# Interleave the Q/K projections and their evacuations with the first attention score units, on TensorE, ScalarE and VectorE

A Trainium2 kernel in raw Bass, reviewed for correctness before it was run.

## The reference

~~~python
import numpy as np
import jax
import jax.numpy as jnp
def _softmax(x, axis=-1):
    return jax.nn.softmax(x, axis=axis)
def _gelu(x):
    return jax.nn.gelu(x, approximate=True)
def _silu(x):
    return jax.nn.silu(x)
def _sigmoid(x):
    return jax.nn.sigmoid(x)
def _layernorm(x, axis=-1, eps=1e-05):
    m = jnp.mean(x, axis=axis, keepdims=True)
    v = jnp.var(x, axis=axis, keepdims=True)
    return (x - m) / jnp.sqrt(v + eps)
def _scatter_add(tgt, idx, src, axis=0):
    return tgt.at[idx].add(src)
def _segment_sum(src, seg, n):
    return jax.ops.segment_sum(src, seg, n)
kernel_name = 'mk_vit_tower_postln_d1_tok_img512_r4_fbab72'
def setup_inputs(seed: int=0):
    np.random.seed(seed)
    _w = jnp.asarray
    def _rec_inputs():
        import jax
        import jax.numpy as jnp
        _rk = jax.random.key(seed)
        x = 7.57192e-06 + 1.00007 * jax.random.normal(jax.random.fold_in(_rk, 1), (64, 84, 84, 3), jnp.float32)
        return x
    x = _rec_inputs()
    def _L0_tok_setup():
        import jax, jax.numpy as jnp
        import numpy as np
        B, H, W, C = (64, 224, 224, 3)
        P, D = (16, 128)
        LN_EPS = 0.001
        def _shift4(x):
            pad = lambda a, spec: jnp.pad(a, spec)
            right = pad(x[:, :, :-1, :], ((0, 0), (0, 0), (1, 0), (0, 0)))
            left = pad(x[:, :, 1:, :], ((0, 0), (0, 0), (0, 1), (0, 0)))
            down = pad(x[:, :-1, :, :], ((0, 0), (1, 0), (0, 0), (0, 0)))
            up = pad(x[:, 1:, :, :], ((0, 0), (0, 1), (0, 0), (0, 0)))
            return [right, left, down, up]
        key = jax.random.key(seed)
        k0, k1, k2 = jax.random.split(key, 3)
        x = jax.random.normal(k0, (B, H, W, C), jnp.float32)
        conv_w = jax.random.normal(k1, (P, P, 5 * C, D), jnp.float32) * 0.02
        conv_b = jnp.zeros((D,), jnp.float32)
        gamma = jnp.ones((D,), jnp.float32)
        beta = jnp.zeros((D,), jnp.float32)
        dense_w = jax.random.normal(k2, (D, D), jnp.float32) * 0.02
        dense_b = jnp.zeros((D,), jnp.float32)
        return {'x': x, 'conv_w': conv_w, 'conv_b': conv_b, 'gamma': gamma, 'beta': beta, 'dense_w': dense_w, 'dense_b': dense_b}
    _L0_tok_all = _L0_tok_setup()
    _L0_tok_in = {k: v for k, v in _L0_tok_all.items() if k in ('conv_w', 'conv_b', 'gamma', 'beta', 'dense_w', 'dense_b')}
    del _L0_tok_all
    def _L0_attn_setup():
        import jax, jax.numpy as jnp
        import numpy as np
        B, S, D = (2, 512, 128)
        H = 8
        G = 4
        LAMBDA_INIT = 0.2
        EPS = 1e-05
        key = jax.random.key(seed)
        ks = jax.random.split(key, 16)
        n = jax.random.normal
        return {'x': n(ks[0], (B, S, D), jnp.float32), 'K1_w': n(ks[1], (D, D), jnp.float32) * 0.02, 'K1_b': n(ks[2], (D,), jnp.float32) * 0.02, 'Q1_w': n(ks[3], (D, D), jnp.float32) * 0.02, 'K2_w': n(ks[4], (D, D), jnp.float32) * 0.02, 'K2_b': n(ks[5], (D,), jnp.float32) * 0.02, 'Q2_w': n(ks[6], (D, D), jnp.float32) * 0.02, 'V_w': n(ks[7], (D, D), jnp.float32) * 0.02, 'lambda_q1': n(ks[8], (H, 1), jnp.float32), 'lambda_k1': n(ks[9], (H, 1), jnp.float32), 'lambda_q2': n(ks[10], (H, 1), jnp.float32), 'lambda_k2': n(ks[11], (H, 1), jnp.float32), 'gn_w': jnp.ones((D,), jnp.float32), 'gn_b': jnp.zeros((D,), jnp.float32), 'out_w': n(ks[12], (D, D), jnp.float32) * 0.02, 'out_b': n(ks[13], (D,), jnp.float32) * 0.02}
    _L0_attn_all = _L0_attn_setup()
    _L0_attn_in = {k: v for k, v in _L0_attn_all.items() if k in ('K1_w', 'K1_b', 'Q1_w', 'K2_w', 'K2_b', 'Q2_w', 'V_w', 'lambda_q1', 'lambda_k1', 'lambda_q2', 'lambda_k2', 'gn_w', 'gn_b', 'out_w', 'out_b')}
    del _L0_attn_all
    def _L0_ffn_setup():
        import jax, jax.numpy as jnp
        import numpy as np
        B, S, D, F, E = (8, 1024, 128, 512, 8)
        INIT_LAMBDA = 0.2
        LN_EPS = 1e-05
        LN_MERGE = 0.03
        key = jax.random.key(seed)
        ks = jax.random.split(key, 12)
        n = lambda k, shp, s=1.0: jax.random.normal(k, shp, dtype=jnp.float32) * s
        return {'hidden_states': n(ks[0], (B, S, D)), 'gfc1_w': n(ks[1], (D, D), 0.01), 'gfc1_b': jnp.zeros((D,), jnp.float32), 'gfc2_w': n(ks[2], (E, D), 0.01), 'gfc2_b': jnp.full((E,), INIT_LAMBDA, dtype=jnp.float32), 'W1': n(ks[3], (F, D), 0.02), 'b1': jnp.zeros((F,), jnp.float32), 'W2': n(ks[4], (D, F), 0.02), 'b2': jnp.zeros((D,), jnp.float32), 'ln_g': jnp.ones((D,), jnp.float32), 'ln_b': jnp.zeros((D,), jnp.float32), 'tv_W1': n(ks[5], (E, F, D), 0.02), 'tv_b1': n(ks[6], (E, F), 0.02), 'tv_W2': n(ks[7], (E, D, F), 0.02), 'tv_b2': n(ks[8], (E, D), 0.02), 'tv_ln_g': n(ks[9], (E, D), 0.02), 'tv_ln_b': n(ks[10], (E, D), 0.02)}
    _L0_ffn_all = _L0_ffn_setup()
    _L0_ffn_in = {k: v for k, v in _L0_ffn_all.items() if k in ('gfc1_w', 'gfc1_b', 'gfc2_w', 'gfc2_b', 'W1', 'b1', 'W2', 'b2', 'ln_g', 'ln_b', 'tv_W1', 'tv_b1', 'tv_W2', 'tv_b2', 'tv_ln_g', 'tv_ln_b')}
    del _L0_ffn_all
    return {'x': x, 'L0_tok_conv_w': _L0_tok_in['conv_w'], 'L0_tok_conv_b': _L0_tok_in['conv_b'], 'L0_tok_gamma': _L0_tok_in['gamma'], 'L0_tok_beta': _L0_tok_in['beta'], 'L0_tok_dense_w': _L0_tok_in['dense_w'], 'L0_tok_dense_b': _L0_tok_in['dense_b'], 'L0_attn_K1_w': _L0_attn_in['K1_w'], 'L0_attn_K1_b': _L0_attn_in['K1_b'], 'L0_attn_Q1_w': _L0_attn_in['Q1_w'], 'L0_attn_K2_w': _L0_attn_in['K2_w'], 'L0_attn_K2_b': _L0_attn_in['K2_b'], 'L0_attn_Q2_w': _L0_attn_in['Q2_w'], 'L0_attn_V_w': _L0_attn_in['V_w'], 'L0_attn_lambda_q1': _L0_attn_in['lambda_q1'], 'L0_attn_lambda_k1': _L0_attn_in['lambda_k1'], 'L0_attn_lambda_q2': _L0_attn_in['lambda_q2'], 'L0_attn_lambda_k2': _L0_attn_in['lambda_k2'], 'L0_attn_gn_w': _L0_attn_in['gn_w'], 'L0_attn_gn_b': _L0_attn_in['gn_b'], 'L0_attn_out_w': _L0_attn_in['out_w'], 'L0_attn_out_b': _L0_attn_in['out_b'], 'L0_ffn_gfc1_w': _L0_ffn_in['gfc1_w'], 'L0_ffn_gfc1_b': _L0_ffn_in['gfc1_b'], 'L0_ffn_gfc2_w': _L0_ffn_in['gfc2_w'], 'L0_ffn_gfc2_b': _L0_ffn_in['gfc2_b'], 'L0_ffn_W1': _L0_ffn_in['W1'], 'L0_ffn_b1': _L0_ffn_in['b1'], 'L0_ffn_W2': _L0_ffn_in['W2'], 'L0_ffn_b2': _L0_ffn_in['b2'], 'L0_ffn_ln_g': _L0_ffn_in['ln_g'], 'L0_ffn_ln_b': _L0_ffn_in['ln_b'], 'L0_ffn_tv_W1': _L0_ffn_in['tv_W1'], 'L0_ffn_tv_b1': _L0_ffn_in['tv_b1'], 'L0_ffn_tv_W2': _L0_ffn_in['tv_W2'], 'L0_ffn_tv_b2': _L0_ffn_in['tv_b2'], 'L0_ffn_tv_ln_g': _L0_ffn_in['tv_ln_g'], 'L0_ffn_tv_ln_b': _L0_ffn_in['tv_ln_b']}
def reference(x, L0_tok_conv_w, L0_tok_conv_b, L0_tok_gamma, L0_tok_beta, L0_tok_dense_w, L0_tok_dense_b, L0_attn_K1_w, L0_attn_K1_b, L0_attn_Q1_w, L0_attn_K2_w, L0_attn_K2_b, L0_attn_Q2_w, L0_attn_V_w, L0_attn_lambda_q1, L0_attn_lambda_k1, L0_attn_lambda_q2, L0_attn_lambda_k2, L0_attn_gn_w, L0_attn_gn_b, L0_attn_out_w, L0_attn_out_b, L0_ffn_gfc1_w, L0_ffn_gfc1_b, L0_ffn_gfc2_w, L0_ffn_gfc2_b, L0_ffn_W1, L0_ffn_b1, L0_ffn_W2, L0_ffn_b2, L0_ffn_ln_g, L0_ffn_ln_b, L0_ffn_tv_W1, L0_ffn_tv_b1, L0_ffn_tv_W2, L0_ffn_tv_b2, L0_ffn_tv_ln_g, L0_ffn_tv_ln_b):
    import jax
    import jax.numpy as jnp
    def _L0_tok_ref(x, conv_w, conv_b, gamma, beta, dense_w, dense_b):
        import jax, jax.numpy as jnp
        import numpy as np
        B, H, W, C = (64, 224, 224, 3)
        P, D = (16, 128)
        LN_EPS = 0.001
        def _shift4(x):
            pad = lambda a, spec: jnp.pad(a, spec)
            right = pad(x[:, :, :-1, :], ((0, 0), (0, 0), (1, 0), (0, 0)))
            left = pad(x[:, :, 1:, :], ((0, 0), (0, 0), (0, 1), (0, 0)))
            down = pad(x[:, :-1, :, :], ((0, 0), (1, 0), (0, 0), (0, 0)))
            up = pad(x[:, 1:, :, :], ((0, 0), (0, 1), (0, 0), (0, 0)))
            return [right, left, down, up]
        xs = jnp.concatenate([x, *_shift4(x)], axis=-1)
        y = jax.lax.conv_general_dilated(xs, conv_w, window_strides=(P, P), padding='VALID', dimension_numbers=('NHWC', 'HWIO', 'NHWC')) + conv_b
        y = y.reshape(y.shape[0], -1, D)
        mu = jnp.mean(y, axis=-1, keepdims=True)
        var = jnp.mean(jnp.square(y - mu), axis=-1, keepdims=True)
        y = (y - mu) * jax.lax.rsqrt(var + LN_EPS) * gamma + beta
        return y @ dense_w + dense_b
    def _L0_attn_ref(x, K1_w, K1_b, Q1_w, K2_w, K2_b, Q2_w, V_w, lambda_q1, lambda_k1, lambda_q2, lambda_k2, gn_w, gn_b, out_w, out_b):
        import jax, jax.numpy as jnp
        import numpy as np
        B, S, D = (2, 512, 128)
        H = 8
        G = 4
        LAMBDA_INIT = 0.2
        EPS = 1e-05
        b, s, d = x.shape
        hd = d // H
        def heads(t):
            return t.reshape(b, s, H, hd).transpose(0, 2, 1, 3)
        q1 = heads(x @ Q1_w.T)
        k1 = heads(x @ K1_w.T + K1_b)
        q2 = heads(x @ Q2_w.T)
        k2 = heads(x @ K2_w.T + K2_b)
        v = heads(x @ V_w.T)
        scale = hd ** 0.5
        a1 = jax.nn.softmax(jnp.einsum('bhqd,bhkd->bhqk', q1, k1) / scale, axis=-1)
        a2 = jax.nn.softmax(jnp.einsum('bhqd,bhkd->bhqk', q2, k2) / scale, axis=-1)
        lam = jnp.exp(lambda_q1 * lambda_k1) - jnp.exp(lambda_q2 * lambda_k2) + LAMBDA_INIT
        attn = a1 - lam.reshape(1, H, 1, 1) * a2
        o = jnp.einsum('bhqk,bhkd->bhqd', attn, v)
        o = o.transpose(0, 2, 1, 3).reshape(b, s, d)
        xc = o.transpose(0, 2, 1).reshape(b, G, d // G, s)
        mu = xc.mean(axis=(2, 3), keepdims=True)
        var = xc.var(axis=(2, 3), keepdims=True)
        xn = ((xc - mu) * jax.lax.rsqrt(var + EPS)).reshape(b, d, s)
        xn = xn * gn_w[None, :, None] + gn_b[None, :, None]
        y = xn.transpose(0, 2, 1) @ out_w.T + out_b
        return y
    def _L0_ffn_ref(hidden_states, gfc1_w, gfc1_b, gfc2_w, gfc2_b, W1, b1, W2, b2, ln_g, ln_b, tv_W1, tv_b1, tv_W2, tv_b2, tv_ln_g, tv_ln_b):
        import jax, jax.numpy as jnp
        import numpy as np
        B, S, D, F, E = (8, 1024, 128, 512, 8)
        INIT_LAMBDA = 0.2
        LN_EPS = 1e-05
        LN_MERGE = 0.03
        x = hidden_states
        gh = jax.nn.relu(jnp.einsum('bsd,hd->bsh', x, gfc1_w) + gfc1_b)
        g = (jnp.einsum('bsh,eh->bse', gh, gfc2_w) + gfc2_b).mean(axis=1)
        W1m = W1 + jnp.einsum('be,efd->bfd', g, tv_W1)
        b1m = b1 + g @ tv_b1
        W2m = W2 + jnp.einsum('be,edf->bdf', g, tv_W2)
        b2m = b2 + g @ tv_b2
        lng = ln_g + LN_MERGE * (tv_ln_g - ln_g).sum(axis=0)
        lnb = ln_b + LN_MERGE * (tv_ln_b - ln_b).sum(axis=0)
        h = jax.nn.relu(jnp.einsum('bsd,bfd->bsf', x, W1m) + b1m[:, None, :])
        out = jnp.einsum('bsf,bdf->bsd', h, W2m) + b2m[:, None, :]
        res = x + out
        mu = res.mean(axis=-1, keepdims=True)
        var = res.var(axis=-1, keepdims=True)
        return (res - mu) * jax.lax.rsqrt(var + LN_EPS) * lng + lnb
    h = _L0_tok_ref(x, L0_tok_conv_w, L0_tok_conv_b, L0_tok_gamma, L0_tok_beta, L0_tok_dense_w, L0_tok_dense_b)
    h = _layernorm(h + _L0_attn_ref(h, L0_attn_K1_w, L0_attn_K1_b, L0_attn_Q1_w, L0_attn_K2_w, L0_attn_K2_b, L0_attn_Q2_w, L0_attn_V_w, L0_attn_lambda_q1, L0_attn_lambda_k1, L0_attn_lambda_q2, L0_attn_lambda_k2, L0_attn_gn_w, L0_attn_gn_b, L0_attn_out_w, L0_attn_out_b), axis=-1)
    h = _layernorm(h + _L0_ffn_ref(h, L0_ffn_gfc1_w, L0_ffn_gfc1_b, L0_ffn_gfc2_w, L0_ffn_gfc2_b, L0_ffn_W1, L0_ffn_b1, L0_ffn_W2, L0_ffn_b2, L0_ffn_ln_g, L0_ffn_ln_b, L0_ffn_tv_W1, L0_ffn_tv_b1, L0_ffn_tv_W2, L0_ffn_tv_b2, L0_ffn_tv_ln_g, L0_ffn_tv_ln_b), axis=-1)
    return h
_drawn_inputs = setup_inputs
def setup_inputs(seed=0):
    import zlib
    import numpy as np
    out = dict(_drawn_inputs(seed))
    spreads = {'L0_tok_conv_b': (0.0, 0.1),
     'L0_tok_gamma': (1.0, 0.2),
     'L0_tok_beta': (0.0, 0.1),
     'L0_tok_dense_b': (0.0, 0.1),
     'L0_attn_gn_w': (1.0, 0.2),
     'L0_attn_gn_b': (0.0, 0.1),
     'L0_ffn_gfc1_b': (0.0, 0.8),
     'L0_ffn_gfc2_b': (0.20000000298023224, 0.6),
     'L0_ffn_b1': (0.0, 0.532),
     'L0_ffn_b2': (0.0, 0.278),
     'L0_ffn_ln_g': (1.0, 0.2),
     'L0_ffn_ln_b': (0.0, 0.1)}
    factors = {'L0_attn_K1_w': 8.0,
     'L0_attn_K1_b': 64.0,
     'L0_attn_Q1_w': 8.0,
     'L0_attn_K2_w': 8.0,
     'L0_attn_K2_b': 64.0,
     'L0_attn_Q2_w': 8.0,
     'L0_ffn_gfc1_w': 8.0,
     'L0_ffn_gfc2_w': 8.0,
     'L0_ffn_tv_W1': 3.266,
     'L0_ffn_tv_b1': 8.0,
     'L0_ffn_tv_W2': 2.738,
     'L0_ffn_tv_b2': 8.0,
     'L0_ffn_tv_ln_g': 53.188,
     'L0_ffn_tv_ln_b': 58.314}
    for name, (base, spread) in spreads.items():
        noise = np.random.default_rng([zlib.crc32(name.encode()), seed]).standard_normal(out[name].shape)
        drawn = base * np.exp(spread * noise) if base else spread * noise
        out[name] = jnp.asarray(drawn.astype(out[name].dtype))
    for name, factor in factors.items():
        out[name] = (out[name] * factor).astype(out[name].dtype)
    return out
~~~

## The kernel before

This version passed the check below.

Parts that the change does not touch are left out, as marked.

~~~python
import concourse.bass as bass
from concourse import mybir
from contextlib import ExitStack
P = 128
NI, NS = 64, 25
NTOK = NI * NS
D, H, HD = 128, 8, 16
F, NE = 512, 8
KT = 8
NP = KT // 2
NSH = 5
TM = 128
ST = 2 * TM
NSTEP = -(-NTOK // ST)
NTILE = -(-NTOK // TM)
NQ = 4
QI, QT = NI // NQ, NTOK // NQ
NG = NI // 4
NC = F // P
PAD = 8
TP = NTOK + PAD
NPS = NG // 2
LAG = 3
NU8 = NG // 2
UI = NI // NU8
UC = 2 * 2 * H * NS
UX = 2 * 2 * H
ES = 3
NJ = 2
SJ = P // NJ
TERMS = [(0, 0), (0, 1), (0, 2), (1, 0), (1, 1), (2, 0)]
RE = NE * NJ
RB = len(TERMS) * RE
R = RB + 3 * NJ
WROW = NC * SJ * P
NU = P // RE
HE, HB = WROW // NU // 2, NJ * WROW // P // 2
HS = HE + HB
NR = 4
NK = SJ // NR
KR = (NE + 1) * NJ
G0 = RB - RE
WSLOT = NK * P
_COLS = [("gamma", 1), ("beta", 1), ("ident", 128), ("dense_w", 128), ("dense_b", 1),
         ("q1", 128), ("k1", 128), ("q2", 128), ("k2", 128), ("v", 128), ("o", 128),
         ("gfc1", 128), ("gfc2", R), ("gpart", 3), ("k1_b", 1), ("k2_b", 1),
         ("gn_w", 1), ("gn_b", 1), ("out_b", 1), ("gfc1_b", 1), ("gate_b", 1), ("even", 1), ("odd", 1),
# ... lines 48 to 53 left out
NCONST = _at
NFIRST = COL["q1"][0]
# ... lines 56 to 58 left out
def build(nc, cst_d, wconv_d, xcol_d, tvw_d, sce_d, scb_d, out_d):
    f32 = mybir.dt.float32
    bf16 = mybir.dt.bfloat16
    ALU = mybir.AluOpType
    ACT = mybir.ActivationFunctionType
    AX = mybir.AxisListType
    ctx = ExitStack()
    with ctx:
        def sb(name, cols, rows=P, dt=f32):
            return ctx.enter_context(nc.sbuf_tensor(name, [rows, cols], dt))
        def sem(name):
            return ctx.enter_context(nc.semaphore(name))
# ... lines 71 to 76 left out
        t1 = sb("t1", NG * P)
        t2 = sb("t2", TP)
        t3 = sb("t3", TP)
        t4 = sb("t4", NG * P)
        t5 = sb("t5", NG * P)
        t6 = sb("t6", NG * P)
        PS = ctx.enter_context(nc.psum_tensor("PS", [P, 8, 512], f32))
# ... lines 84 to 99 left out
        E = take(ES * UC).rearrange("p (u c) -> p u c", u=ES)
        prob = take(2 * 4 * H * 32).rearrange("p (n r x k) -> p n r x k", n=2, r=4, x=8)
        probT = t6[:, 0:2 * 4 * H * 32].rearrange("p (n r x q) -> p n r x q", n=2, r=4, x=8)
        otmp = t5[:, NTOK:NTOK + QT].rearrange("p (i g q) -> p i g q", i=4, g=4)
        gns = t3[:, 0:4 * NI].rearrange("p (a b) -> p a b", a=4)
        wm = [arena[:, i * NI * P:(i + 1) * NI * P].rearrange("p (x b y) -> p b x y", x=NR * NQ, b=NI) for i in range(2)]
# ... lines 106 to 116 left out
        lamw = sb("lamw", UX)
        lprod = sb("lprod", 2 * H)
        lexp = sb("lexp", 2 * H)
        neglam = sb("neglam", 2 * H)
        kb = sb("kb", 4)
# ... lines 122 to 151 left out
        dense_done = sem("dense_done")
        h_ready = sem("h_ready")
        small_done = sem("small_done")
        obias_ready = sem("obias_ready")
# ... lines 156 to 158 left out
        probs_zeroed = sem("probs_zeroed")
        proj_done = [sem(f"proj_done{w}") for w in range(4)]
        proj_ready = [sem(f"proj_ready{w}") for w in range(4)]
        v_done = sem("v_done")
        v_ready = [sem("v_ready_act"), sem("v_ready_dve")]
        lprod_ready = sem("lprod_ready")
        lexp_ready = sem("lexp_ready")
        neglam_ready = sem("neglam_ready")
        lamw_ready = sem("lamw_ready")
# ... lines 168 to 218 left out
        ident = C("ident")
        steps_for = [-(-min(NTOK, QT * (c + 1)) // ST) for c in range(NQ)]
        bank2 = [0, 1, 2, 4, 5, 6, 7, 3]
        gbank = [bank2[2 * c] for c in range(NQ)]
        HT, HI = NTOK // 2, NI // 2
# ... lines 224 to 294 left out
        def _(pool):
            pool.memset(epsc[:, 0:1], 1e-3).then_inc(eps_set, 1)
            pool.memset(epsc[:, 1:2], 1e-5).then_inc(eps_set, 1)
            pool.memset(t2[:, NTOK:NTOK + PAD], 0.0).then_inc(pads_set, 1)
            pool.memset(lamw[:, :], 1.0).then_inc(eps_set, 1)
            pool.memset(t3[:, NTOK:TP], 0.0).then_inc(pads_set, 1)
            pool.memset(rowc[:, :], 0.0).then_inc(rowc_zeroed, 1)
            pool.wait_ge(cst_loaded, 16)
            for w, name in enumerate(("k1_b", "k2_b")):
                for m, mask in enumerate(("even", "odd")):
                    pool.tensor_tensor(kb[:, 2 * w + m:2 * w + m + 1], C(name), C(mask), ALU.mult).then_inc(kb_ready, 1)
            pool.wait_ge(conv_done, NSTEP)
# ... lines 307 to 337 left out
                               lnaff[:, D:2 * D].unsqueeze(1).to_broadcast([P, NG, D]), ALU.add).then_inc(x2b_ready, 1)
            pool.wait_ge(x2b_ready, 1)
            for s in range(NPS):
                pool.wait_ge(norm_done[2], 2 * (s + 1))
                c = slice(s * ST, (s + 1) * ST)
                v = t4[:, c].rearrange("p (t d) -> p t d", d=D)
                pool.tensor_tensor(v, v, lnaff[:, 0:D].unsqueeze(1).to_broadcast([P, 2, D]), ALU.mult).then_inc(aff_part, 1)
                pool.wait_ge(aff_part, s + 1)
                pool.tensor_tensor(t4[:, c], t4[:, c], t1[:, c], ALU.add).then_inc(aff_done, 1)
        @block.scalar
        def _(act):
            def ln_sd(L, s, eps):
                n, rows, nt, end = tiles(L, s)
                act.wait_ge(aggr_done[L], end)
                if L == 1 and s == 0:
                    act.wait_ge(root_warm, 1)
                v = mv[L][0:rows, :].rearrange("p (t x) -> p t x", x=2)[:, 2 * s:2 * s + nt, 1]
                act.activation(sd[L][0:rows, 2 * s:2 * s + nt], v, ACT.Sqrt, bias=epsc[0:rows, eps:eps + 1]).then_inc(sd_done[L], 1)
            act.wait_ge(eps_set, 2)
            act.activation(sd[1][:, 0:2], epsc[:, :], ACT.Sqrt).then_inc(root_warm, 1)
            def z_evac(s):
                n = step_tokens(s)[0]
                act.wait_ge(trans_done[0], s + 1)
                act.activation(t1[:, s * ST:s * ST + n], PS[:, s, 0:n], ACT.Identity, bias=C("beta"), scale=C("gamma")).then_inc(z_ready, 1)
            for s in range(NSTEP):
                ln_sd(0, s, 0)
                if s == 0:
                    act.wait_ge(first_loaded, 16)
                if s >= 2:
                    z_evac(s - 2)
            def h_evac(c):
                act.wait_ge(dense_done, c + 1)
                act.activation(t2[:, c * QT:(c + 1) * QT], PS[:, c, 0:QT], ACT.Identity, bias=C("dense_b")).then_inc(h_ready, 1)
            h_evac(0)
            z_evac(NSTEP - 2)
            h_evac(1)
            z_evac(NSTEP - 1)
            h_evac(2)
            h_evac(3)
            act.wait_ge(kb_ready, 4)
            for c in range(NQ):
                act.wait_ge(proj_done[0], c + 1)
                act.activation(qT[0][:, c * QT:(c + 1) * QT], PS[:, 4, 0:QT], ACT.Copy).then_inc(proj_ready[0], 1)
                act.wait_ge(proj_done[3], c + 1)
                src = PS[:, 7, 0:QT].rearrange("p (u k) -> p u k", u=2)
                for m, mask in enumerate(("even", "odd")):
                    act.activation(kX[:, 2 * c:2 * c + 2, 1, m, :], src, ACT.Identity,
                                   bias=kb[:, 2 + m:3 + m], scale=C(mask)).then_inc(proj_ready[3], 1)
            act.wait_ge(lprod_ready, 2)
            act.activation(lexp[:, :], lprod[:, :], ACT.Exp).then_inc(lexp_ready, 1)
            def v_evac(v):
                act.wait_ge(v_done, v + 1)
                act.activation(vtok[:, 4 * v:4 * v + 4, :], PS[:, 4 + v, :].rearrange("p (g c) -> p g c", g=4), ACT.Copy).then_inc(v_ready[0], 1)
            def o_part(k):
                h = k % 2
                act.wait_ge(pv_done, k + 1)
                if k >= 2:
                    act.wait_ge(o_ready, 2 * (k - 1))
                src = PS[:, 4 + 2 * h:6 + 2 * h, 0:4 * 2 * NS].rearrange("p i (g m q) -> p i g m q", g=4, m=2)[:, :, :, 0, :]
                act.activation(otmp[:, 2 * h:2 * h + 2], src, ACT.Copy, scale=C("even")).then_inc(otmp_done, 1)
            def group_square(hf):
                c = slice(hf * HT, (hf + 1) * HT)
                act.wait_ge(gcent_done, hf + 1)
                act.activation(t5[:, c], t4[:, c], ACT.Square).then_inc(gsq_done, 1)
            def group_sd(hf):
                act.wait_ge(gvar_done, hf + 1)
                act.activation(gns[:, 2, hf * HI:(hf + 1) * HI], gvar[hf], ACT.Sqrt, bias=epsc[:, 1:2]).then_inc(gsd_done, 1)
            for u in range(NU8):
                act.wait_ge(shifted, u + 1)
                act.activation(E[:, u % ES, :], E[:, u % ES, :], ACT.Exp, scale=HD ** -0.5).then_inc(exp_done, 1)
                if u < 2:
                    v_evac(2 * u)
                if u == 2:
                    act.wait_ge(obias_ready, 1)
                    act.wait_ge(v_done, NQ)
                    act.activation(t2[:, 0:NTOK], t2[:, 0:NTOK], ACT.Identity, bias=obias[:, :]).then_inc(hb_ready, 1)
                if u >= 5:
                    o_part(u - 5)
            o_part(3)
            group_square(0)
            o_part(4)
            o_part(5)
            group_sd(0)
            o_part(6)
            o_part(7)
            group_square(1)
            ln_sd(1, 0, 1)
            ln_sd(1, 1, 1)
            group_sd(1)
            ln_sd(1, 2, 1)
            def x2_evac(s):
                act.wait_ge(trans_done[1], s + 1)
                src = PS[:, bank2[s], 0:ST].rearrange("p (b q) -> p b q", q=32)[:, :, 0:NS]
                act.activation(t3[:, s * 8 * NS:(s + 1) * 8 * NS].rearrange("p (b q) -> p b q", q=NS), src, ACT.Copy).then_inc(x2_ready, 1)
            def gate_relu(c):
                act.wait_ge(gfc1_done, c + 1)
                act.activation(t5[:, c * QT:(c + 1) * QT], PS[:, gbank[c], 0:QT], ACT.Relu, bias=C("gfc1_b")).then_inc(gh_ready, 1)
            for s in range(NPS):
                if s >= 3:
                    ln_sd(1, s, 1)
                if s >= 2:
                    x2_evac(s - 2)
            gate_relu(0)
            x2_evac(NPS - 2)
            gate_relu(1)
            x2_evac(NPS - 1)
            gate_relu(2)
            gate_relu(3)
            def htok_evac(i):
                act.wait_ge(pre_done, i + 1)
                if i >= NQ:
                    act.wait_ge(htrans_done, i - NQ + 1)
                act.activation(t1[:, (i % NQ) * 512:(i % NQ + 1) * 512].rearrange("p (g j s) -> p g j s", j=NJ, s=SJ),
                               PS[:, 4 + i % 2, :].rearrange("p (g s j) -> p g j s", j=NJ, s=SJ), ACT.Copy).then_inc(htok_ready, 1)
            def hidden_relu(i):
                c, q = i // NQ, i % NQ
                act.wait_ge(biased, i + 1)
                v = hidv[:, c, q * QT:(q + 1) * QT]
                act.activation(v, v, ACT.Relu).then_inc(hid_ready, 1)
            for cc in range(2 * NC):
# ... lines 458 to 491 left out
        def _(dve):
            for i in range(KT // 2):
                k = slice(2 * i, 2 * i + 2)
                dve.wait_ge(w_loaded[i], 16)
                v = w5.rearrange("p (k g d) -> p k d g", k=KT, g=NSH)[:, k]
                dve.tensor_reduce(weff[:, k, :], v, AX.X, ALU.add).then_inc(weff_ready, 1)
            def ln_stats(L, s, src):
                n, rows, nt, end = tiles(L, s)
                for t in range(nt):
                    i = 2 * s + t
                    dve.bn_stats(st[L][0:rows, 6 * i:6 * i + 6], src(t, rows)).then_inc(stats_done[L], 1)
                for t in range(nt):
                    i = 2 * s + t
                    dve.wait_ge(stats_done[L], i + 1)
                    dve.bn_aggr(mv[L][0:rows, 2 * i:2 * i + 2], st[L][0:rows, 6 * i:6 * i + 6]).then_inc(aggr_done[L], 1)
            def ln_norm(L, s, src, dst):
                n, rows, nt, end = tiles(L, s)
                dve.wait_ge(sd_done[L], s + 1)
                dve.reciprocal(rs[L][0:rows, 2 * s:2 * s + nt], sd[L][0:rows, 2 * s:2 * s + nt]).then_inc(rstd_done[L], 1)
                dve.wait_ge(rstd_done[L], s + 1)
                for t in range(nt):
                    i = 2 * s + t
                    dve.tensor_scalar(dst[0:rows, i * TM:(i + 1) * TM], src(t, rows), mv[L][0:rows, 2 * i:2 * i + 1],
                                      rs[L][0:rows, i:i + 1], ALU.subtract, ALU.mult).then_inc(norm_done[L], 1)
            def bank_tile(b):
                return lambda t, rows: PS[0:rows, b, t * TM:(t + 1) * TM]
            for s in range(NSTEP + 1):
                if s < NSTEP:
                    dve.wait_ge(conv_done, s + 1)
                    ln_stats(0, s, bank_tile(s))
                if s >= 1:
                    ln_norm(0, s - 1, bank_tile(s - 1), t6)
            dve.wait_ge(cst_loaded, 16)
            lam = C("lam")
            for i in range(2):
                dve.tensor_tensor(lprod[:, i * H:(i + 1) * H], lam[:, 2 * i * H:(2 * i + 1) * H],
                                  lam[:, (2 * i + 1) * H:(2 * i + 2) * H], ALU.mult).then_inc(lprod_ready, 1)
            dve.wait_ge(small_done, 1)
            dve.tensor_scalar(obias[:, :], PS[:, 7, 0:1], C("out_b"), None, ALU.add).then_inc(obias_ready, 1)
            dve.tensor_copy(lnaff[:, :], PS[:, 7, 128:128 + 2 * D]).then_inc(lnaff_ready, 1)
            dve.wait_ge(kb_ready, 4)
            for c in range(NQ):
                dve.wait_ge(proj_done[1], c + 1)
                src = PS[:, 5, 0:QT].rearrange("p (u k) -> p u k", u=2)
                for m, mask in enumerate(("even", "odd")):
                    dve.tensor_scalar(kX[:, 2 * c:2 * c + 2, 0, m, :], src, C(mask), kb[:, m:m + 1],
                                      ALU.mult, ALU.add).then_inc(proj_ready[1], 1)
                dve.wait_ge(proj_done[2], c + 1)
                dve.tensor_copy(qT[1][:, c * QT:(c + 1) * QT], PS[:, 6, 0:QT]).then_inc(proj_ready[2], 1)
            def v_evac(v):
                dve.wait_ge(v_done, v + 1)
                dve.tensor_copy(vtok[:, 4 * v:4 * v + 4, :], PS[:, 4 + v, :].rearrange("p (g c) -> p g c", g=4)).then_inc(v_ready[1], 1)
            def soft_shift(u):
                bank, slot = 2 * (u % 2), u % ES
                c = slice(UX * slot, UX * slot + UX)
                src = PS[:, bank:bank + 2, 0:UC // 2].rearrange("p g (x k) -> p g x k", k=NS)
                mxv = mx[:, c].rearrange("p (g x) -> p g x", g=2)
                dve.wait_ge(scores_done, u + 1)
                dve.tensor_reduce(mxv, src, AX.X, ALU.max).then_inc(max_done, 1)
                dve.wait_ge(max_done, u + 1)
                if u >= ES:
                    dve.wait_ge(prob_done, u - ES + 1)
                dve.tensor_tensor(E[:, slot, :].rearrange("p (g x k) -> p g x k", g=2, k=NS), src,
                                  mxv.unsqueeze(3).to_broadcast([P, 2, UX // 2, NS]), ALU.subtract).then_inc(shifted, 1)
            def soft_sum(u):
                slot = u % ES
                c = slice(UX * slot, UX * slot + UX)
                dve.wait_ge(exp_done, u + 1)
                dve.tensor_reduce(sm[:, c], E[:, slot, :].rearrange("p (x k) -> p x k", k=NS), AX.X, ALU.add).then_inc(sum_done, 1)
                dve.wait_ge(sum_done, u + 1)
                if u >= ES:
                    dve.wait_ge(wr_done, u - ES + 1)
                dve.reciprocal(rec[:, c], sm[:, c]).then_inc(rec_done, 1)
            def prob_transpose(n):
                dve.wait_ge(prob_done, 2 * (n + 1))
                if n >= 2:
                    dve.wait_ge(pv_done, 2 * (n - 1))
                dve.transpose(probT[:, n % 2].rearrange("p r x q -> p (r x q)"),
                              prob[:, n % 2].rearrange("p r x k -> p (r x k)")).then_inc(probT_done, 1)
            oT = t1[:, 0:NTOK].rearrange("p (n g i q) -> p n i g q", n=NQ, g=4, i=4)
            def o_sum(k):
                n, h = k // 2, k % 2
                dve.wait_ge(otmp_done, k + 1)
                for i in (2 * h, 2 * h + 1):
                    src = PS[:, 4 + i, 0:4 * 2 * NS].rearrange("p (g m q) -> p g m q", g=4, m=2)[:, :, 1, :]
                    dve.scalar_tensor_tensor(out=oT[:, n, i], in0=src, scalar=C("odd"), in1=otmp[:, i],
                                             op0=ALU.mult, op1=ALU.add).then_inc(o_ready, 1)
            def by_image(t, hf):
                return t[:, hf * HT:(hf + 1) * HT].rearrange("p (b k) -> p b k", k=NS)
            def group_sum(hf):
                dve.wait_ge(o_ready, 8 * (hf + 1))
                dve.tensor_reduce(gns[:, 0, hf * HI:(hf + 1) * HI], by_image(t1, hf), AX.X, ALU.add).then_inc(gsum_done, 1)
            def group_centre(hf):
                dve.wait_ge(gmean_done, hf + 1)
                dve.tensor_tensor(by_image(t4, hf), by_image(t1, hf), gmean[hf].unsqueeze(2).to_broadcast([P, HI, NS]),
                                  ALU.subtract).then_inc(gcent_done, 1)
            def group_square_sum(hf):
                dve.wait_ge(gsq_done, hf + 1)
                dve.tensor_reduce(gns[:, 1, hf * HI:(hf + 1) * HI], by_image(t5, hf), AX.X, ALU.add).then_inc(gsqsum_done, 1)
            def group_scale(hf):
                b = slice(hf * HI, (hf + 1) * HI)
                dve.wait_ge(gsd_done, hf + 1)
                dve.reciprocal(gns[:, 3, b], gns[:, 2, b]).then_inc(grstd_done, 1)
                dve.wait_ge(grstd_done, hf + 1)
                v = by_image(t4, hf)
                dve.wait_ge(gcent_done, hf + 1)
                dve.scalar_tensor_tensor(out=v, in0=v, scalar=C("gn_w"), in1=gns[:, 3, b].unsqueeze(2).to_broadcast([P, HI, NS]),
                                         op0=ALU.mult, op1=ALU.mult).then_inc(xn_ready, 1)
            soft_shift(0)
            dve.wait_ge(lexp_ready, 1)
            dve.tensor_tensor(neglam[:, 0:H], lexp[:, H:2 * H], lexp[:, 0:H], ALU.subtract).then_inc(neglam_ready, 1)
            dve.wait_ge(neglam_ready, 1)
            dve.tensor_scalar(neglam[:, H:2 * H], neglam[:, 0:H], -0.2, None, ALU.add).then_inc(neglam_ready, 1)
            soft_shift(1)
            soft_sum(0)
            v_evac(1)
            v_evac(3)
            for u in range(2, NU8):
                soft_shift(u)
                soft_sum(u - 1)
                if u in (3, 5, 7):
                    prob_transpose((u - 3) // 2)
                if u >= 5:
                    o_sum(u - 5)
            soft_sum(NU8 - 1)
            o_sum(3)
            group_sum(0)
            group_centre(0)
            prob_transpose(3)
            o_sum(4)
            o_sum(5)
            group_square_sum(0)
            group_scale(0)
            o_sum(6)
            o_sum(7)
            group_sum(1)
            def attn_stats(s):
                dve.wait_ge(attn_done, s + 1)
                ln_stats(1, s, bank_tile(bank2[s]))
            attn_stats(0)
            group_centre(1)
            attn_stats(1)
            group_square_sum(1)
            attn_stats(2)
            group_scale(1)
            for s in range(NPS + 1):
                if 3 <= s < NPS:
                    attn_stats(s)
                if s >= 1:
                    ln_norm(1, s - 1, bank_tile(bank2[s - 1]), t6)
            for c in range(NQ):
                dve.wait_ge(gh_ready, c + 1)
                dve.tensor_reduce(ghsum[:, c * QI:(c + 1) * QI], t5[:, c * QT:(c + 1) * QT].rearrange("p (b k) -> p b k", k=NS),
                                  AX.X, ALU.add).then_inc(ghsum_done, 1)
            dve.wait_ge(gfc2_done, 1)
            dve.wait_ge(rows_loaded, 16 * (NR + 2))
            dve.tensor_scalar(gate1, PS[:, 1, 0:NI], 1.0 / NS, rowc[:, 0:1], ALU.mult, ALU.add).then_inc(gate1_done, 1)
            dve.wait_ge(gate1_done, 1)
            for j in range(NJ):
                dve.tensor_scalar(gates[:, :].rearrange("p (b j) -> p j b", j=NJ)[:, j], gate1, rowc[:, 3 + j:4 + j], None,
                                  ALU.mult).then_inc(gates_ready, 1)
            def hidden_bias(i):
                c, q = i // NQ, i % NQ
                dve.wait_ge(htrans_done, i + 1)
                dve.tensor_tensor(hidv[:, c, q * QT:(q + 1) * QT].rearrange("p (b k) -> p b k", k=NS),
                                  PS[:, 6 + i % 2, :].rearrange("p (b k) -> p b k", k=32)[:, :, 0:NS],
                                  b1m[:, c, q * QI:(q + 1) * QI].unsqueeze(2).to_broadcast([P, QI, NS]), ALU.add).then_inc(biased, 1)
# ... lines 659 to 708 left out
        def _(pe):
# ... lines 710 to 713 left out
                    i = 2 * s + t
                    mm = pe.transpose(PS[:, bank, t * TM:t * TM + rows], src[0:rows, i * TM:(i + 1) * TM], ident[0:rows, 0:rows])
                mm.then_inc(trans_done[L], 1)
            def conv(s, j):
                n, rows, nt = step_tokens(s)
                pe.wait_ge(x_loaded[j][s], 16)
                for t in range(nt):
                    for k in range(2 * j, 2 * j + 2):
                        if s == 0 and t == 0 and k == 2 * j:
                            pe.wait_ge(weff_ready, j + 1)
                        mm = pe.matmul(PS[0:rows, s, t * TM:(t + 1) * TM], xs(s)[:, k, t * TM:t * TM + rows], weff[:, k, :],
                                       start=(t == 0 and k == 0), stop=(k == KT - 1), skip_group_check=True)
                if j == NP - 1:
                    mm.then_inc(conv_done, 1)
            def dense(c):
                pe.wait_ge(z_ready, steps_for[c])
                pe.matmul(PS[:, c, 0:QT], C("dense_w"), t1[:, c * QT:(c + 1) * QT], start=True, stop=True).then_inc(dense_done, 1)
            for j in range(NP - 1):
                for s in range(NSTEP):
                    conv(s, j)
            for s in range(NSTEP):
                conv(s, NP - 1)
                if s == 1:
                    pe.wait_ge(first_loaded, 16)
                if s >= 2:
                    transposes(0, s - 2, s - 2, t6)
                if s == NSTEP - 2:
                    dense(0)
            dense(1)
            transposes(0, NSTEP - 2, NSTEP - 2, t6)
            dense(2)
            transposes(0, NSTEP - 1, NSTEP - 1, t6)
            pe.wait_ge(cst_loaded, 16)
            pe.matmul(PS[:, 7, 0:1], C("o"), C("gn_b"), start=True, stop=True)
            pe.matmul(PS[:, 7, 128:256], C("coef", NE + 1), C("ln_g", NE + 1), start=True, stop=True)
            pe.matmul(PS[:, 7, 256:384], C("coef", NE + 1), C("ln_b", NE + 1), start=True, stop=True).then_inc(small_done, 1)
            dense(3)
            pe.wait_ge(obias_ready, 1)
            pe.wait_ge(lnaff_ready, 1)
            for c in range(NQ):
                pe.wait_ge(h_ready, c + 1)
                for w, name in enumerate(("q1", "k1", "q2", "k2")):
                    if c >= 1:
                        pe.wait_ge(proj_ready[w], (2 if w in (1, 3) else 1) * c)
                    pe.matmul(PS[:, 4 + w, 0:QT], C(name), t2[:, c * QT:(c + 1) * QT], start=True, stop=True).then_inc(proj_done[w], 1)
            def v_proj():
                for v in range(4):
                    pe.wait_ge(proj_ready[v], 2 * NQ if v in (1, 3) else NQ)
                    for g in range(4):
                        for i in range(4):
                            c = ((4 * v + g) * 4 + i) * NS
                            mm = pe.matmul(PS[32 * i:32 * i + 32, 4 + v, g * D:(g + 1) * D], t2[:, c:c + 32], C("v"), start=True, stop=True)
                    mm.then_inc(v_done, 1)
            def scores(u):
                slot = u % 2
                for w in range(4):
                    pe.wait_ge(proj_ready[w], (2 if w in (1, 3) else 1) * (u // 2 + 1))
                if u >= 2:
                    pe.wait_ge(shifted, u - 1)
                for r in range(4):
                    f = slice(32 * r, 32 * r + 32)
                    if r == 2:
                        mm.then_inc(half_scored, 1)
                        pe.wait_ge(half_scored, u + 1)
                    for b in range(2):
                        for il in range(UI):
                            im = u * UI + il
                            c = (r // 2) * 8 * NS + b * 4 * NS + (il // 4) * 2 * NS
                            mm = pe.matmul(PS[32 * (il % 4):32 * (il % 4) + 32, 2 * slot + r % 2, c:c + 2 * NS],
                                           qT[b][f, im * NS:im * NS + 32], kX[f, u, b, :, il * NS:(il + 1) * NS], start=True, stop=True)
                mm.then_inc(scores_done, 1)
            def values(k):
                n, h = k // 2, k % 2
                pe.wait_ge(probT_done, n + 1)
                if k >= 2:
                    pe.wait_ge(o_ready, 2 * (k - 1))
                for i in (2 * h, 2 * h + 1):
                    for g in range(4):
                        for r in range(4):
                            mm = pe.matmul(PS[32 * r:32 * r + 32, 4 + i, g * 2 * NS:(g + 1) * 2 * NS],
                                           vtok[32 * i:32 * i + 32, 4 * n + g, 32 * r:32 * r + 32],
                                           probT[32 * i:32 * i + 32, n % 2, 2 * (r % 2) + r // 2, 2 * g:2 * g + 2, 0:NS], start=True, stop=True)
                mm.then_inc(pv_done, 1)
            pe.wait_ge(pads_set, 5)
            scores(0)
            scores(1)
            v_proj()
            for u in range(2, 6):
                scores(u)
            pe.wait_ge(v_ready[0], 2)
            pe.wait_ge(v_ready[1], 2)
            values(0)
            scores(6)
            values(1)
            scores(7)
            values(2)
            values(3)
            def group_mean(hf):
                pe.wait_ge(gsum_done, hf + 1)
                if hf == 0:
                    pe.wait_ge(shifted, NU8)
                else:
                    pe.wait_ge(gsd_done, hf)
                pe.matmul(gmean[hf], C("gnsum"), gns[:, 0, hf * HI:(hf + 1) * HI], start=True, stop=True).then_inc(gmean_done, 1)
            def group_var(hf):
                pe.wait_ge(gsqsum_done, hf + 1)
                pe.matmul(gvar[hf], C("gnsum"), gns[:, 1, hf * HI:(hf + 1) * HI], start=True, stop=True).then_inc(gvar_done, 1)
            def out_rows(s):
                for g in range(2):
                    for i in range(4):
                        yield g, ((2 * s + g) * 4 + i) * NS, PS[32 * i:32 * i + 32, bank2[s], g * D:(g + 1) * D]
            def residual(s):
                for g, c, o in out_rows(s):
                    pe.matmul(o, t2[:, c:c + 32], ident, start=(g == 0), stop=False, skip_group_check=True)
            def out_proj(s):
                for g, c, o in out_rows(s):
                    mm = pe.matmul(o, t4[:, c:c + 32], C("o"), start=False, stop=True, skip_group_check=True)
                mm.then_inc(attn_done, 1)
            def gate_hidden(c):
                pe.wait_ge(x2_ready, 2 * c + 2)
                pe.matmul(PS[:, gbank[c], 0:QT], C("gfc1"), t3[:, c * QT:(c + 1) * QT], start=True, stop=True).then_inc(gfc1_done, 1)
            pe.wait_ge(hb_ready, 1)
            pe.wait_ge(shifted, NU8 - 1)
            residual(0)
            residual(1)
            values(4)
            group_mean(0)
# ... lines 841 to 865 left out
            def keep_clock(n, bank):
                for _ in range(n):
                    pe.matmul(PS[:, bank, 0:P], ident, ident, start=True, stop=True)
            transposes(1, NPS - 3, bank2[NPS - 3], t6)
            gate_hidden(1)
# ... lines 871 to 878 left out
            for r in range(NR):
                mm = pe.matmul(PS[32 * r:32 * r + KR, 1, 0:NI], C("gfc2")[:, G0:G0 + KR], ghsum, start=True, stop=True)
            mm.then_inc(gfc2_done, 1)
            keep_clock(5, 0)
            pe.wait_ge(gates_ready, NJ)
            def merge(cc, q):
# ... lines 885 to 891 left out
                for k in range(4):
                    w = slice((cc % NC) * WSLOT + (4 * q + k) * P, (cc % NC) * WSLOT + (4 * q + k + 1) * P)
                    for r in range(NR):
                        mm = pe.matmul(PS[:, merge_bank(n) + r, :].rearrange("p (b k j) -> p k b j", k=4, j=NJ)[:, k], wrow[32 * r:32 * r + KR, w],
                                       gates[32 * r:32 * r + KR, :], start=True, stop=True)
                mm.then_inc(merge_done, 1)
            def hidden_transpose(i):
# ... lines 899 to 907 left out
            def apply1(c, q):
# ... lines 909 to 911 left out
                for b in range(QI):
                    im = q * QI + b
                    mm = pe.matmul(PS[32 * (b % 4):32 * (b % 4) + 32, 4 + i % 2, (b // 4) * P:(b // 4 + 1) * P],
                                   t3[:, im * NS:im * NS + 32], wm[c % 2][:, im, :], start=True, stop=True)
                mm.then_inc(pre_done, 1)
                if i >= 1:
                    hidden_transpose(i - 1)
            def apply2(c, q):
# ... lines 920 to 930 left out
                pe.matmul(PS[:, 4 + q, c * D:(c + 1) * D], gtok[:, im:im + 4, :].rearrange("p b q -> p (b q)"),
                          tvb[:, F:F + D].rearrange("p (j s) -> p s j", j=NJ), start=(c == 0), stop=False, skip_group_check=True)
                for b in range(QI):
                    im = q * QI + b
                    mm = pe.matmul(PS[32 * (b % 4):32 * (b % 4) + 32, 4 + q, (b // 4) * D:(b // 4 + 1) * D],
                                   hidv[:, c, im * NS:im * NS + 32], wm[c % 2][:, im, :],
                                   start=False, stop=(c == NC - 1), skip_group_check=True)
                if c == NC - 1:
                    mm.then_inc(ffn_done, 1)
                elif q == NQ - 1:
                    mm.then_inc(applied, 1)
            for cc in range(2 * NC + 1):
                for q in range(NQ):
# ... lines 944 to 948 left out
                    if (cc, q) == (1, 0):
                        for c in range(NC):
                            mm = pe.matmul(PS[:, 6, c * NI:(c + 1) * NI], tvb[:, c * P:(c + 1) * P], gate1[0:KR], start=True, stop=True)
                        mm.then_inc(b1_done, 1)
                    if (cc, q) == (NC + 1, 0):
# ... lines 954 to 958 left out
def _layout(np, i):
# ... lines 960 to 978 left out
    w5 = np.zeros((18, 18, 3, NSH, D), f4)
    for g, (r, c) in enumerate(((1, 1), (1, 0), (1, 2), (0, 1), (2, 1))):
        w5[r:r + 16, c:c + 16, :, g] = w[:, :, g]
    wc = np.zeros((KT * P, NSH, D), f4)
# ... lines 983 to 991 left out
    put("dense_w", a["L0_tok_dense_w"])
    for name, src in (("q1", "Q1"), ("k1", "K1"), ("q2", "Q2"), ("k2", "K2"), ("v", "V"), ("o", "out")):
        put(name, a[f"L0_attn_{src}_w"].T)
    put("gfc1", a["L0_ffn_gfc1_w"].T)
# ... lines 996 to 1007 left out
    gpart = np.zeros((R, 3), f4)
    for t, (_, gp) in enumerate(TERMS):
        gpart[t * RE:(t + 1) * RE, gp] = 1
    gpart[RB:, 0] = 1
# ... lines 1012 to 1020 left out
    put("slice", np.tile(np.eye(NJ, dtype=f4), (R // NJ, 1)))
    put("tvb1", rows(a["L0_ffn_tv_b1"], a["L0_ffn_b1"], True))
    put("tvb2", rows(a["L0_ffn_tv_b2"], a["L0_ffn_b2"], True))
    put("ln_g", np.concatenate([a["L0_ffn_ln_g"][None], a["L0_ffn_tv_ln_g"]]))
    put("ln_b", np.concatenate([a["L0_ffn_ln_b"][None], a["L0_ffn_tv_ln_b"]]))
# ... lines 1026 to 1029 left out
    put("ident", np.eye(P, dtype=f4))
    lam = np.concatenate([a["L0_attn_lambda_" + n].reshape(-1) for n in ("q1", "k1", "q2", "k2")])
    put("lam", np.broadcast_to(lam, (P, 4 * H)))
    def halves(tv, base):
# ... lines 1034 to 1045 left out
def kernel(**inputs):
# ... lines 1047 to 1053 left out
    d = {n: nc.dram_tensor(n, v.shape, f32, kind="ExternalInput").ap() for n, v in arrays.items()}
    out = nc.dram_tensor("out", (NTOK, D), f32, kind="ExternalOutput").ap()
# ... lines 1056 to 1058 left out
    sce = nc.dram_tensor("parts_tv", (2, 3, P, 2 * HE), bf16, kind="Internal").ap()
    scb = nc.dram_tensor("parts_base", (2, 3, P, 2 * HB), bf16, kind="Internal").ap()
# ... lines 1061 to 1064 left out
~~~

## The change

The four projection chunks no longer all run before the first score matmul. TensorE issues chunk 0 and most of chunk 1, starts `scores(0)` and `scores(1)`, and fits the remaining projections between later score units. ScalarE and VectorE evacuate projection chunks between softmax steps through `proj_evac(c)`, so the softmax pipeline starts earlier. The lambda exponential moves ahead of the projections, and the V evacuations move behind the last projection chunk.

~~~diff
--- before.py
+++ after.py
@@ -373,19 +373,19 @@
             h_evac(1)
             z_evac(NSTEP - 1)
             h_evac(2)
             h_evac(3)
+            act.wait_ge(lprod_ready, 2)
+            act.activation(lexp[:, :], lprod[:, :], ACT.Exp).then_inc(lexp_ready, 1)
             act.wait_ge(kb_ready, 4)
-            for c in range(NQ):
+            def proj_evac(c):
                 act.wait_ge(proj_done[0], c + 1)
                 act.activation(qT[0][:, c * QT:(c + 1) * QT], PS[:, 4, 0:QT], ACT.Copy).then_inc(proj_ready[0], 1)
                 act.wait_ge(proj_done[3], c + 1)
                 src = PS[:, 7, 0:QT].rearrange("p (u k) -> p u k", u=2)
                 for m, mask in enumerate(("even", "odd")):
                     act.activation(kX[:, 2 * c:2 * c + 2, 1, m, :], src, ACT.Identity,
                                    bias=kb[:, 2 + m:3 + m], scale=C(mask)).then_inc(proj_ready[3], 1)
-            act.wait_ge(lprod_ready, 2)
-            act.activation(lexp[:, :], lprod[:, :], ACT.Exp).then_inc(lexp_ready, 1)
             def v_evac(v):
                 act.wait_ge(v_done, v + 1)
                 act.activation(vtok[:, 4 * v:4 * v + 4, :], PS[:, 4 + v, :].rearrange("p (g c) -> p g c", g=4), ACT.Copy).then_inc(v_ready[0], 1)
             def o_part(k):
@@ -401,14 +401,18 @@
                 act.activation(t5[:, c], t4[:, c], ACT.Square).then_inc(gsq_done, 1)
             def group_sd(hf):
                 act.wait_ge(gvar_done, hf + 1)
                 act.activation(gns[:, 2, hf * HI:(hf + 1) * HI], gvar[hf], ACT.Sqrt, bias=epsc[:, 1:2]).then_inc(gsd_done, 1)
+            proj_evac(0)
+            proj_evac(1)
             for u in range(NU8):
                 act.wait_ge(shifted, u + 1)
                 act.activation(E[:, u % ES, :], E[:, u % ES, :], ACT.Exp, scale=HD ** -0.5).then_inc(exp_done, 1)
                 if u < 2:
-                    v_evac(2 * u)
+                    proj_evac(2 + u)
                 if u == 2:
+                    v_evac(0)
+                    v_evac(2)
                     act.wait_ge(obias_ready, 1)
                     act.wait_ge(v_done, NQ)
                     act.activation(t2[:, 0:NTOK], t2[:, 0:NTOK], ACT.Identity, bias=obias[:, :]).then_inc(hb_ready, 1)
                 if u >= 5:
@@ -529,9 +533,9 @@
             dve.wait_ge(small_done, 1)
             dve.tensor_scalar(obias[:, :], PS[:, 7, 0:1], C("out_b"), None, ALU.add).then_inc(obias_ready, 1)
             dve.tensor_copy(lnaff[:, :], PS[:, 7, 128:128 + 2 * D]).then_inc(lnaff_ready, 1)
             dve.wait_ge(kb_ready, 4)
-            for c in range(NQ):
+            def proj_evac(c):
                 dve.wait_ge(proj_done[1], c + 1)
                 src = PS[:, 5, 0:QT].rearrange("p (u k) -> p u k", u=2)
                 for m, mask in enumerate(("even", "odd")):
                     dve.tensor_scalar(kX[:, 2 * c:2 * c + 2, 0, m, :], src, C(mask), kb[:, m:m + 1],
@@ -596,20 +600,26 @@
                 v = by_image(t4, hf)
                 dve.wait_ge(gcent_done, hf + 1)
                 dve.scalar_tensor_tensor(out=v, in0=v, scalar=C("gn_w"), in1=gns[:, 3, b].unsqueeze(2).to_broadcast([P, HI, NS]),
                                          op0=ALU.mult, op1=ALU.mult).then_inc(xn_ready, 1)
-            soft_shift(0)
+            proj_evac(0)
             dve.wait_ge(lexp_ready, 1)
             dve.tensor_tensor(neglam[:, 0:H], lexp[:, H:2 * H], lexp[:, 0:H], ALU.subtract).then_inc(neglam_ready, 1)
             dve.wait_ge(neglam_ready, 1)
             dve.tensor_scalar(neglam[:, H:2 * H], neglam[:, 0:H], -0.2, None, ALU.add).then_inc(neglam_ready, 1)
+            proj_evac(1)
+            soft_shift(0)
             soft_shift(1)
+            proj_evac(2)
             soft_sum(0)
-            v_evac(1)
-            v_evac(3)
             for u in range(2, NU8):
                 soft_shift(u)
+                if u == 2:
+                    proj_evac(3)
                 soft_sum(u - 1)
+                if u == 3:
+                    v_evac(1)
+                    v_evac(3)
                 if u in (3, 5, 7):
                     prob_transpose((u - 3) // 2)
                 if u >= 5:
                     o_sum(u - 5)
@@ -749,14 +759,14 @@
             pe.matmul(PS[:, 7, 256:384], C("coef", NE + 1), C("ln_b", NE + 1), start=True, stop=True).then_inc(small_done, 1)
             dense(3)
             pe.wait_ge(obias_ready, 1)
             pe.wait_ge(lnaff_ready, 1)
-            for c in range(NQ):
+            def proj(c, ws):
                 pe.wait_ge(h_ready, c + 1)
-                for w, name in enumerate(("q1", "k1", "q2", "k2")):
+                for w in ws:
                     if c >= 1:
                         pe.wait_ge(proj_ready[w], (2 if w in (1, 3) else 1) * c)
-                    pe.matmul(PS[:, 4 + w, 0:QT], C(name), t2[:, c * QT:(c + 1) * QT], start=True, stop=True).then_inc(proj_done[w], 1)
+                    pe.matmul(PS[:, 4 + w, 0:QT], C(("q1", "k1", "q2", "k2")[w]), t2[:, c * QT:(c + 1) * QT], start=True, stop=True).then_inc(proj_done[w], 1)
             def v_proj():
                 for v in range(4):
                     pe.wait_ge(proj_ready[v], 2 * NQ if v in (1, 3) else NQ)
                     for g in range(4):
@@ -793,13 +803,21 @@
                             mm = pe.matmul(PS[32 * r:32 * r + 32, 4 + i, g * 2 * NS:(g + 1) * 2 * NS],
                                            vtok[32 * i:32 * i + 32, 4 * n + g, 32 * r:32 * r + 32],
                                            probT[32 * i:32 * i + 32, n % 2, 2 * (r % 2) + r // 2, 2 * g:2 * g + 2, 0:NS], start=True, stop=True)
                 mm.then_inc(pv_done, 1)
+            proj(0, range(4))
+            proj(1, range(3))
+            pe.wait_ge(h_ready, NQ)
             pe.wait_ge(pads_set, 5)
             scores(0)
             scores(1)
+            proj(1, [3])
+            proj(2, range(4))
+            scores(2)
+            proj(3, range(4))
+            scores(3)
             v_proj()
-            for u in range(2, 6):
+            for u in range(4, 6):
                 scores(u)
             pe.wait_ge(v_ready[0], 2)
             pe.wait_ge(v_ready[1], 2)
             values(0)
~~~

## The check

The check is the build for the chip, then a run in the instruction-level simulator with its race detector on. The run must end, and the outputs must be finite and agree with the reference within bounds. The ways it can end:

A. it passes
B. a data race: two accesses to the same memory (SBUF, PSUM or DRAM) that nothing orders, a PSUM bank conflict among them
C. a semaphore race: a wait that different increments can meet, or an increment or clear that is not ordered with a wait and can change what the wait sees
D. deadlock or hang: instructions wait on each other for ever, whether the build finds the cycle, the simulator stops, or the run times out
E. NaN or inf turns up in an output or on the way
F. wrong values: finite, but they differ from the reference by more than the check allows
G. a read of memory that was never written or still holds another tile's data, or an access out of bounds
H. the build refuses the kernel: no space, an operand or instruction that the hardware rules do not allow, or a check of the builder such as low-precision accumulation
I. the chip stops the program with an error

## The review, before the run

**PSUM banks 4 to 7 (projections, then V).** `proj(c, ws)` keeps the wait on `proj_ready[w]` for c chunks before it overwrites bank `4 + w`. `v_proj` waits for all chunks of its bank (`2 * NQ if v in (1, 3) else NQ`). `values(0)` follows both `v_ready` waits. Safe.

**PSUM banks 0 to 3 (dense output, then scores).** ScalarE reads these banks in `h_evac`. The new `pe.wait_ge(h_ready, NQ)` precedes `scores(0)`, and `scores(u)` from u = 2 waits `shifted >= u - 1`. Safe.

**t2.** The in-place `hb_ready` write waits `v_done >= NQ`. That increment follows every projection and V matmul in TensorE order. Safe.

**Deadlock.**
- `proj(1, range(3))` needs only the chunk 0 evacuations.
- ScalarE's `proj_evac(1)` blocks on `proj_done[3] >= 2`, which `proj(1, [3])` supplies after `scores(1)`. Neither `scores(0)` nor `scores(1)` needs anything later from ScalarE.
- `proj(2)` needs `proj_ready` 2, 4, 2, 4, all from `proj_evac(1)`.
- `scores(2)` needs `shifted >= 1`. VectorE reaches `soft_shift(0)` after its `proj_evac(1)`.
- `proj(3)` needs 3, 6, 3, 6. ScalarE gives its part after exp(0) and VectorE after `soft_shift(1)`.
- `v_proj` needs 4, 8, 4, 8. ScalarE gives them after exp(1) and VectorE after `soft_shift(2)`.
- The V evacuations (ScalarE at u = 2, VectorE at u = 3) follow `scores(3)`, whose `shifted >= 2` is already met.

No cycle was found.

**Semaphores.** Each `proj_done[w]` and `proj_ready[w]` still has one incrementing engine and rises in chunk order. `lexp_ready` and `neglam_ready` keep their counts. E slots are still guarded by `prob_done`.

**kX.** `scores(u)` reads unit u only, and units 2c and 2c+1 belong to chunk c. The wait for `u // 2 + 1` chunks covers this exactly.

**qT: the least trusted place.** The stationary operand is `qT[b][f, im * NS:im * NS + 32]`, which is 32 columns for an image of 25 tokens. It runs 7 columns into the next image. A chunk is QT = 400 columns, or 16 images.
- `scores(1)` has im = 8 to 15, and im = 15 reads columns 375:407. Columns 400 to 406 belong to chunk 1.
- The wait in `scores(1)` is for `u // 2 + 1 = 1` chunk, so `proj_ready` 1, 2, 1, 2. It asks nothing of chunk 1.
- Chunk 1 of `qT[0]` is written by ScalarE in `proj_evac(1)`, and chunk 1 of `qT[1]` by VectorE in its own. Both are released by `proj(1, range(3))`, just before the scores. That orders the projection matmul before the evacuation, but not the evacuation before the score read.
- The `h_ready` wait is met by earlier work, and `scores(1)` has no `shifted` wait. The first TensorE wait that implies chunk 1 is in qT is `proj(2, range(4))`, issued after `scores(1)`.

The old order hid this: the c = 3 projections had waited for three chunks before any score ran. The other odd units remain covered. `scores(3)` reads to column 807, and `proj(3)` before it waited for chunk 2. `scores(5)` reads to 1207, and `v_proj` waited for chunk 3. `scores(7)` reads the pad.

The Trainium skill's architecture overview says engines run in parallel and synchronise only through semaphores, so VectorE and ScalarE writes here are unordered with TensorE's read. By timing the evacuations probably land first, since `scores(0)` alone is 64 matmuls. The extra columns only feed output rows 25 to 31 of each 32-row block, which `0:NS` in `values` drops. Values should therefore agree, but a race detector should report the pair. A never-written read is unlikely.

**Numerics and build.** The arithmetic, shapes and operands are unchanged.

Chances: A 9%, B 84%, C 1%, D 2%, E 1%, F 1%, G 2%, H 0%, I 0%.

Forecast: B

## The result

The version failed with a data race.

~~~text
RaceCondition: Single-core race (core 0)
READ(arena) without proper synchronization with prior op WRITE(arena) which is Activation instruction #24, but this READ is only synchronized with Activation instructions through #23.
Prior Instruction I-383 : ACT Activation wait:S[proj_done0]>=2 out=[dt.float32@arena_set+400:[[16384, 128], [1, 400]]] in=[dt.float32@PS_set+2048:[[4096, 128], [1, 400]], 0, 1, 0] func=ActivationFunctionType.Copy  update:S[proj_ready0]++1
Current Instruction I-1614 :  PE Matmult out=[dt.float32@PS_set+394290:[[4096, 32], [1, 50]]] in=[dt.float32@arena_set+4191:[[16384, 32], [200, 2], [1, 25]], dt.float32@arena_set+375:[[16384, 32], [1, 32]]] start_tensor_calc=True stop_tensor_calc=True tile_size=(32, 32) tile_position=(0, 96) 
~~~

## The repair

A later version passed the same check. Against the failing version:

~~~diff
--- before.py
+++ after.py
@@ -783,20 +783,21 @@
                 for r in range(4):
                     f = slice(32 * r, 32 * r + 32)
                     if r == 2:
                         mm.then_inc(half_scored, 1)
                         pe.wait_ge(half_scored, u + 1)
                     for b in range(2):
                         for il in range(UI):
                             im = u * UI + il
                             c = (r // 2) * 8 * NS + b * 4 * NS + (il // 4) * 2 * NS
-                            mm = pe.matmul(PS[32 * (il % 4):32 * (il % 4) + 32, 2 * slot + r % 2, c:c + 2 * NS],
-                                           qT[b][f, im * NS:im * NS + 32], kX[f, u, b, :, il * NS:(il + 1) * NS], start=True, stop=True)
+                            nq = NS if im % QI == QI - 1 else 32
+                            mm = pe.matmul(PS[32 * (il % 4):32 * (il % 4) + nq, 2 * slot + r % 2, c:c + 2 * NS],
+                                           qT[b][f, im * NS:im * NS + nq], kX[f, u, b, :, il * NS:(il + 1) * NS], start=True, stop=True)
                 mm.then_inc(scores_done, 1)
             def values(k):
                 n, h = k // 2, k % 2
                 pe.wait_ge(probT_done, n + 1)
                 if k >= 2:
                     pe.wait_ge(o_ready, 2 * (k - 1))
                 for i in (2 * h, 2 * h + 1):
                     for g in range(4):
                         for r in range(4):
~~~

## Why

**The fault.** `scores` reads 32 query columns per image, `qT[b][f, im * NS:im * NS + 32]`, although an image has NS = 25 tokens. The last 7 columns belong to the next image. `QT` is 400 columns, which is 16 images, so image 15 ends chunk 0 and its read covers columns 375 to 406. Columns 400 to 406 belong to chunk 1.

`scores(u)` waits only for `u // 2 + 1` chunks. For u = 1 that is one chunk. The count suits kX, which is read unit by unit, but not the query overhang.

**How the message fits.** The reading matmul has its 32-column operand at `arena_set+375`, and 375 = 15 × 25, so im = 15, u = 1, il = 7. Tile position (0, 96) agrees, since il % 4 = 3 and r = 0. The output offset is 394290 = 96 × 4096 + 1024 + 50, which is bank 2 (slot 1, r = 0), column 50, so b = 0.

The writer has `out=[dt.float32@arena_set+400` with 400 columns and waits `S[proj_done0]>=2`. It is the first activation of ScalarE's `proj_evac(1)`.

The numbers #23 and #24 can be counted from the ScalarE code. There is one warm-up root, 7 in `ln_sd`, 7 in `z_evac`, 4 in `h_evac` and one Exp, which makes 20. `proj_evac(0)` issues #21 to #23, and `proj_evac(1)` opens with #24. The wait `proj_ready[3] >= 2` in `scores` proves #23 and nothing later.

**What the change took away.** In code order TensorE now runs `proj(1, range(3))`, `scores(0)`, `scores(1)`, `proj(1, [3])`, `proj(2, range(4))`. The q1 and q2 projections of chunk 1 are issued before the scores and so release the evacuations into `qT`. The first TensorE wait on `proj_ready[0] >= 2` stands in `proj(2, range(4))`, after the read. Before the change the c = 3 projections had waited for three chunks ahead of every score, which ordered the overhang without any line in `scores` saying so.

**The repair.** `nq = NS if im % QI == QI - 1 else 32` picks images 15, 31, 47 and 63, the last of each chunk. The `qT` slice shortened to `nq` makes image 15 read 375 to 399, inside chunk 0. Shortening the PSUM output slice to `nq` rows keeps the output rows equal to the stationary columns. No other lines change.

This is a cure. The overlap is gone, for `qT[0]` and for `qT[1]` alike, and no new wait was needed. Only image 15 required it. Images 31 and 47 were already ordered by `proj(3, range(4))` and by `v_proj`, and image 63 ran only into the pad.

The shorter output leaves partitions 121 to 127 of banks 2 and 3 unwritten by image 15 in its columns, while `soft_shift` still reads all partitions. `dense` had written `PS[:, c, 0:QT]` in those banks, so the rows hold older finite values. The `0:NS` in `values` discards them.

**Not settled.** The message names one pair. The same overhang read of `qT[1]`, written by VectorE, looks unordered too, but no run shows it. Two waits in `scores(1)`, on `proj_ready[0]` and `proj_ready[2]` reaching 2, should also order the reads without a cycle; not run.

## On a chip

The engines on a chip are ordered only by semaphores, as the Trainium skill's architecture overview states, so the read of columns 400 to 406 could return old or new bytes. By the code those bytes reach only score rows 25 to 31 of one block, which stay in their own rows through the softmax and are dropped by `0:NS` in `values`, so the output would probably not change. No chip run is shown, and the lines that form `prob` are left out.

## The review in hindsight

The review was right, and named the exact read, writer and missing wait before the run. The deciding step was to take the operand's real width, not the image's: "im = 15 reads columns 375:407. Columns 400 to 406 belong to chunk 1." It then set that range against the wait for one chunk.

It also separated two orderings that are easily confused: the projection matmul precedes its evacuation, but nothing places the evacuation before the score read. Its account of the old order explains why the earlier version passed.

The units it cleared (`scores(3)`, `scores(5)`, `scores(7)`) hold up on recount. Its expectation that the values would agree was not tested, because the run stopped at the race.

## What to carry to other kernels

When a phase is split so that consumers start before all producers have finished, recheck every consumer's full access range, padding columns included, against the chunk count it waits for. A read rounded up to 32 can cross a chunk boundary even when the extra columns are thrown away later, and the race detector counts those bytes. Look also for orderings that only the old program order gave, such as a later producer's wait that happened to come first. Where the surplus is not needed, shortening the access at the boundary can remove the overlap without a new wait; check then what later instructions read in the output rows that are no longer written, and whether those results are discarded.
